# A change to a kernel

A Trainium2 kernel in raw Bass for eight cores. Each change is traced through the code before it is run; then its result is given, and at the end why.

## The inputs

From the reference program:

~~~python
kernel_name = 'mk_seq_preln_d1_jaxref_1024_773b11'
def setup_inputs(seed: int = 0):
    np.random.seed(seed)
    _w = jnp.asarray
    def _L0_attn_setup():
        import jax, jax.numpy as jnp
        import numpy as np
        key = jax.random.key(seed)
        ks = jax.random.split(key, 5)
        B, T, D = (4, 4096, 1024)
        x = jax.random.normal(ks[0], (B, T, D), dtype=jnp.float32)
        Wqkv = jax.random.normal(ks[1], (D, 3 * D), dtype=jnp.float32) * D ** (-0.5)
        bqkv = jax.random.normal(ks[2], (3 * D,), dtype=jnp.float32) * 0.02
        Wout = jax.random.normal(ks[3], (D, D), dtype=jnp.float32) * D ** (-0.5)
        bout = jax.random.normal(ks[4], (D,), dtype=jnp.float32) * 0.02
        return {'x': x, 'Wqkv': Wqkv, 'bqkv': bqkv, 'Wout': Wout, 'bout': bout}
    _L0_attn_in = _L0_attn_setup()
    def _L0_ffn_setup():
        import jax, jax.numpy as jnp
        import numpy as np
        LN_EPS = 1e-05
        def layer_norm(x, g, b):
            mu = jnp.mean(x, axis=-1, keepdims=True)
            var = jnp.mean(jnp.square(x - mu), axis=-1, keepdims=True)
            return (x - mu) * jax.lax.rsqrt(var + LN_EPS) * g + b
        def ternary_quant(w):
            scale = 1.0 / jnp.clip(jnp.mean(jnp.abs(w)), 1e-05)
            wq = jnp.clip(jnp.round(w * scale), -1.0, 1.0) / scale
            return w + jax.lax.stop_gradient(wq - w)
        key = jax.random.key(seed)
        ks = jax.random.split(key, 3)
        dim, hidden = (1024, 4096)
        B, S = (8, 1024)
        x = jax.random.normal(ks[0], (B, S, dim), dtype=jnp.float32)
        w1 = jax.random.normal(ks[1], (hidden, dim), dtype=jnp.float32) * 0.02
        w2 = jax.random.normal(ks[2], (dim, hidden), dtype=jnp.float32) * 0.02
        return {'x': x, 'ln1_g': jnp.ones((dim,), jnp.float32), 'ln1_b': jnp.zeros((dim,), jnp.float32), 'w1': w1, 'b1': jnp.zeros((hidden,), jnp.float32), 'ln2_g': jnp.ones((hidden,), jnp.float32), 'ln2_b': jnp.zeros((hidden,), jnp.float32), 'w2': w2, 'b2': jnp.zeros((dim,), jnp.float32)}
    _L0_ffn_in = _L0_ffn_setup()
    _d = {
        "L0_attn_x": _L0_attn_in["x"],
        "L0_attn_Wqkv": _L0_attn_in["Wqkv"],
        "L0_attn_bqkv": _L0_attn_in["bqkv"],
        "L0_attn_Wout": _L0_attn_in["Wout"],
        "L0_attn_bout": _L0_attn_in["bout"],
        "L0_ffn_ln1_g": _L0_ffn_in["ln1_g"],
        "L0_ffn_ln1_b": _L0_ffn_in["ln1_b"],
        "L0_ffn_w1": _L0_ffn_in["w1"],
        "L0_ffn_b1": _L0_ffn_in["b1"],
        "L0_ffn_ln2_g": _L0_ffn_in["ln2_g"],
        "L0_ffn_ln2_b": _L0_ffn_in["ln2_b"],
        "L0_ffn_w2": _L0_ffn_in["w2"],
        "L0_ffn_b2": _L0_ffn_in["b2"],
    }
    _x0 = _d["L0_attn_x"]
    _d["L0_attn_x"] = jax.random.normal(jax.random.fold_in(jax.random.key(seed), 1), (8, 4096, 1024), dtype=_x0.dtype)
    del _x0
    return _d
~~~

## The kernel

This version passes the check below. Parts that the changes do not touch are left out, as marked.

~~~python
import numpy as np
import ml_dtypes
from contextlib import ExitStack
from itertools import islice
import concourse.bass as bass
import concourse.mybir as mybir
from concourse.bass_utils import run_bass_kernel_spmd
F32 = mybir.dt.float32
BF16 = mybir.dt.bfloat16
FP8 = mybir.dt.float8e4
I8 = mybir.dt.int8
AF = mybir.ActivationFunctionType
ALU = mybir.AluOpType
AX = mybir.AxisListType
D = 1024
H = 4096
E3 = 3 * D
EPS = 1e-5
C_BQ = 0
C_G1 = 8
C_B1L = 16
# ... lines 22 to 24 left out
N_COLS = 120
# ... lines 26 to 33 left out
    def inc(self, inst, k=1):
        inst.then_inc(self.h, k)
        self.n += k
        return inst
def build_program(T):
    NT = T // 128
    NG = NT // 4
    nc = bass.Bass("TRN2", target_bir_lowering=False)
    x_d = nc.dram_tensor("x", [T, D], F32, kind="ExternalInput").ap()
    wqkv_d = nc.dram_tensor("wqkv", [D, E3], F32, kind="ExternalInput").ap()
    wout_d = nc.dram_tensor("wout", [D, D], F32, kind="ExternalInput").ap()
    w1t_d = nc.dram_tensor("w1t", [D, H], F32, kind="ExternalInput").ap()
    w2t_d = nc.dram_tensor("w2t", [H, D], F32, kind="ExternalInput").ap()
    cols_d = nc.dram_tensor("cols", [128, N_COLS], F32, kind="ExternalInput").ap()
    bkv_d = nc.dram_tensor("bkv", [1, 2 * D], F32, kind="ExternalInput").ap()
    bout_d = nc.dram_tensor("bout", [1, D], F32, kind="ExternalInput").ap()
# ... lines 50 to 56 stand in the diff
        sel_np[32 * j:32 * j + 2, 0:128] = 1.0
        sel_np[32 * j + 2:32 * j + 4, 128:256] = 1.0
# ... lines 59 to 62 left out
    with nc.sbuf_tensor("z1T", [128, 8 * T], BF16) as z1T:
        pass
    with nc.sbuf_tensor("hold_z", [128, 4 * T], F32) as hold_z:
# ... lines 66 to 73 left out
    identb = sb("identb", [128, 128], BF16)
    onesf = sb("onesf", [128, 128], F32)
    cols = sb("cols_sb", [128, N_COLS], F32)
    gb4 = sb("gb4", [128, 160], BF16)
    cst = sb("cst", [128, 4], F32)
    wpart = sb("wpart", [128, 64], F32)
    mc = sb("mc", [128, 12], F32)
    kvc = sb("kvc", [128, 16], F32)
    stA = sb("stA", [128, 64], F32)
    kst = sb("kst", [128, 12], F32)
    qst = sb("qst", [128, 16], F32)
    sB = sb("sB", [128, 64], F32)
# ... lines 86 to 92 left out
    with nc.sbuf_tensor("kb4", [128, 4 * D], F32) as kb4:
        pass
    wq = sbA("wq", [128, 8 * D], BF16)
    with nc.sbuf_tensor("hold_o", [128, 3 * D], F32) as hold_o:
# ... lines 97 to 100 left out
    with nc.sbuf_tensor("brow", [1, 2 * D], F32) as brow:
# ... lines 102 to 116 left out
    wst2 = sbB("wst2", [128, 3 * 512], F32)
# ... lines 118 to 122 left out
    z1 = sbB("z1", [128, 2 * D], BF16)
# ... lines 124 to 136 left out
    h4r = sbC("h4r", [128, 4 * 512], BF16)
# ... lines 138 to 143 left out
    tps = p1.enter_context(nc.psum_tensor("tps", [128, D], BF16))
    mis = p1.enter_context(nc.psum_tensor("mis", [128, 512], F32))
    kvps = [p1.enter_context(nc.psum_tensor(f"kvps{i}", [128, D], F32)) for i in range(3)]
# ... lines 147 to 151 left out
    with nc.psum_tensor("zt2", [128, 1024], BF16) as zt2:
# ... lines 153 to 158 left out
    with nc.psum_tensor("zt3", [128, 1024], BF16) as zt3:
# ... lines 160 to 163 left out
    y2x = p3.enter_context(nc.psum_tensor("y2x", [128, 512], F32))
    y2p = [p3.enter_context(nc.psum_tensor(f"y2p{i}", [128, D], F32)) for i in range(2)]
    p3.close()
    y1p = [y1p0, y1p1]
    def S(name):
# ... lines 169 to 175 stand in the diff
    kwl = [S(f"kwl{i}") for i in range(8)]
    vwl = [S(f"vwl{i}") for i in range(8)]
    wql = S("wql"); wol = [S(f"wol{i}") for i in range(2)]
    idl = S("idl"); coll = S("coll"); bkl = S("bkl"); bkm = S("bkm"); bkd = S("bkd"); boutl = S("boutl")
    b2l = S("b2l"); sell = S("sell")
    cini = S("cini"); gbd = S("gbd")
    bnd = S("bnd"); lsd = S("lsd"); h1d = S("h1d"); tpd = S("tpd"); hev = S("hev")
    kvm = S("kvm"); kve = S("kve"); knd = S("knd"); pd = S("pd"); acd = S("acd")
# ... lines 184 to 195 stand in the diff
             + [hold_o[:, q * D:(q + 1) * D] for q in range(3)]
             + [hold_z[:, (12 + q) * D:(13 + q) * D] for q in range(4)])
# ... lines 198 to 231 left out
    NH = N1H + 2 * 32
    halves = [list(range(3 * t, min(3 * t + 3, NH))) for t in range(NT)]
    assert 3 * (NT - 2) >= NH
# ... lines 235 to 240 left out
        c, qd = i // 4, i % 4
        return w1q[:, c * H + qd * 1024:c * H + (qd + 1) * 1024]
# ... lines 243 to 249 stand in the diff
            return w1_src(i)[:, hh * 512:(hh + 1) * 512]
        r, hh = (h - N1H) // 2, h % 2
        return w2_src(r)[:, hh * 512:(hh + 1) * 512]
# ... lines 253 to 258 left out
    def xslot(n):
        return xr[:, (n % 4) * D:(n % 4 + 1) * D]
    def x2slot(t):
        return x2r[:, (t % 4) * D:(t % 4 + 1) * D]
    def rows(dram, t):
        return dram[t * 128:(t + 1) * 128, :]
# ... lines 265 to 268 left out
    def qchunk(s, e):
        q4 = qT[:, :].rearrange("p (r k) -> p r k", r=4)
        if s % 2 == 0:
            return q4[:, e // 2, (e % 2) * 512:(e % 2 + 1) * 512]
        o = (e % 2) * 512 + (e // 2) * 128
        return q4[:, :, o:o + 128]
# ... lines 275 to 285 left out
    ZT, ZIN = 2, 3
    def zgroup(slot):
        return z1T[:, slot * 4096:(slot + 1) * 4096]
    def ztile(n):
        zg = zgroup(n // 4).rearrange("p (c t) -> p c t", c=8)
        return zg[:, :, (n % 4) * 128:(n % 4 + 1) * 128]
# ... lines 292 to 299 stand in the diff
    def w2blk(r, hh):
        o = hh * 16384 + r * 512
# ... lines 302 to 305 left out
    def s3d(st):
        return st[:, :].rearrange("p (r t) -> p r t", r=16)
    def left(p, r, u):
# ... lines 309 to 315 left out
        st = {3: s4t, 5: s1t, 6: s2t}[p]
# ... lines 317 to 339 left out
    def rd_of(g, p, u):
        return 14 * (g - 1) + pseq.index((p, u)) + 1
    def out_order(g):
        return [4 * g + i for i in ((0, 1, 2, 3) if g == 0 else (2, 3, 0, 1))]
    stores = [t for g in range(NG) for t in out_order(g)]
    with es, nc.Block() as block:
        @block.sync
# ... lines 347 to 366 stand in the diff
            sy.wait_ge(kwl[6].h, 16)
            load_x(3)
            for j in range(NT):
                sy.wait_ge(h1d.h, j + 1)
                if j < 4:
                    sy.wait_ge((vwl[1], vwl[3], vwl[5], vwl[7])[j].h, 16)
                load_x(j + 4)
                if j == 2:
                    sy.wait_ge(bkm.h, 2)
# ... lines 376 to 406 stand in the diff
        def _(gp):
            for c in range(8):
                kwl[c].inc(gp.dma_start(out=wkv[:, c * 2 * D:c * 2 * D + D],
                                        in_=wqkv_d[c * 128:(c + 1) * 128, D:2 * D]), 16)
            for c in range(8):
                vwl[c].inc(gp.dma_start(out=wkv[:, c * 2 * D + D:(c + 1) * 2 * D],
                                        in_=wqkv_d[c * 128:(c + 1) * 128, 2 * D:3 * D]), 16)
            acd.inc(gp.memset(acc[:, :], 0.0))
            def accumulate(u):
                gp.wait_ge(pd.h, u + 1)
                gp.wait_ge(acd.h, u + 1)
                acd.inc(gp.tensor_tensor(out=acc[:, :], in0=acc[:, :], in1=vbuf(u),
                                         op=ALU.add))
            for j in range(NT):
                if j >= 1:
                    accumulate(j - 1)
                if 22 <= j < 26:
                    gp.wait_ge(wca.h, held_done(j - 22))
# ... lines 425 to 427 left out
                if j == 29:
                    gp.wait_ge(wca.h, held_done(4, 5, 6))
# ... lines 430 to 433 left out
            gp.wait_ge(acd.h, NT + 1)
# ... lines 435 to 437 left out
            def xb(t):
                n = NT + t
                if t == 0:
                    gp.wait_ge(boutl.h, 16)
                gp.wait_ge(xl[n % 4].h, 16 * (n // 4 + 1))
                xbd.inc(gp.tensor_tensor(out=xslot(n), in0=xslot(n), in1=boutb[:, :],
                                         op=ALU.add))
            def norm_add(s, e):
                gp.wait_ge(qrd.h, 8 * s + e + 1)
                b = sq[:, (e % 2) * 512:(e % 2 + 1) * 512]
                if e == 0:
                    if s >= 1:
                        gp.wait_ge(qnm.h, s)
                    nad.inc(gp.tensor_copy(out=nacc[:, :], in_=b))
                else:
                    gp.wait_ge(nad.h, 8 * s + e)
# ... lines 454 to 460 left out
            for t in range(NT):
                s, i = t // 4, t % 4
                if t + 1 < NT:
                    xb(t + 1)
# ... lines 465 to 470 stand in the diff
                    gp.wait_ge(sqd.h, k + 1)
                    a = accq[:, (g % 2) * 512:(g % 2 + 1) * 512]
                    b = sqb[:, (m % 2) * 512:(m % 2 + 1) * 512]
                    if m == 0:
                        if g >= 2:
                            gp.wait_ge(smm.h, g - 1)
                        aqd.inc(gp.tensor_copy(out=a, in_=b))
                    else:
                        gp.wait_ge(aqd.h, k)
                        aqd.inc(gp.tensor_tensor(out=a, in0=a, in1=b, op=ALU.add))
                if g == 0:
                    gp.wait_ge(cbd.h, 2)
                for t in range(4) if g == 0 else ():
                    gp.wait_ge(x2l[t % 4].h, 16 * (t // 4 + 1))
# ... lines 485 to 487 left out
        def _(sc):
# ... lines 489 to 491 left out
            def ln_std(n, tile_scale, tile_bias):
                st = stA[:, (n % 4) * 16:(n % 4 + 1) * 16]
                sc.wait_ge(bnd.h, n + 1)
                lsd.inc(sc.activation(out=st[:, 14:15], in_=st[:, 13:14], func=AF.Sqrt,
                                      scale=tile_scale, bias=tile_bias))
            def wplace(i):
                return wslot(ring_of[i]) if i in ring_of else held_at[wseq[i][1]]
            def load_w(n):
                i = wload[n]
                kind, ch = wseq[i]
                src = w2_src(ch) if kind == "m2" else w1_src(ch)
# ... lines 503 to 506 left out
            def consume(i):
                kind, ch = wseq[i]
# ... lines 509 to 511 left out
                if kind in ("q1", "h1"):
                    r = round_no[i]
                    if r == 0:
                        sc.wait_ge(msc.h, 1)
# ... lines 516 to 521 left out
                else:
                    col = ch if kind == "m1" else 32 + ch
                    junk = wplace(i)
                    if i not in ring_of:
                        junk = jk[:, :]
                        sc.drain()
                    wca.inc(sc.activation(out=junk, in_=wplace(i), func=AF.Abs,
                                          accum_out=wpart[:, col:col + 1]))
                    if i not in ring_of:
                        sc.drain()
# ... lines 532 to 534 left out
            def h1_norm(n):
                st = stA[:, (n % 4) * 16:(n % 4 + 1) * 16]
                sc.wait_ge(rsd.h, n + 1)
                if n >= 2:
                    sc.wait_ge(tpd.h, n - 1)
                h1d.inc(sc.activation(out=h1[:, (n % 2) * D:(n % 2 + 1) * D], in_=xslot(n),
                                      func=AF.Identity, scale=st[:, 15:16],
                                      bias=st[:, 13:14]))
            def k_norm(j):
# ... lines 544 to 547 left out
                sc.drain()
# ... lines 549 to 570 left out
            for j in range(NK, NT):
                if NK < j < NT - 3:
                    ln_std(j + 3, 1.0, cst[:, 0:1])
                k_norm(j)
                if NK < j < NT - 3:
                    h1_norm(j + 3)
# ... lines 577 to 585 stand in the diff
                    sc.wait_ge(q2d.h, h - 1)
                k = 1 if h < N1H else 3
# ... lines 588 to 596 stand in the diff
                src = ps
                if s % 2 == 1:
# ... lines 599 to 606 stand in the diff
                    sc.wait_ge(nad.h, 8 * s + e - 1)
# ... lines 608 to 633 stand in the diff
            for h in range(3):
                load_w2(h)
            for e in range(7):
                q_chunk(0, e)
            for t in range(NT):
                s, i = t // 4, t % 4
                if t == 0:
# ... lines 641 to 667 stand in the diff
                if k >= 2:
                    sc.wait_ge(aqd.h, k - 1)
                sqd.inc(sc.activation(out=sqb[:, (m % 2) * 512:(m % 2 + 1) * 512],
                                      in_=h4r[:, (m % 4) * 512:(m % 4 + 1) * 512],
                                      func=AF.Square))
            def gelu(k):
                m = k % 32
                sc.wait_ge(y1d.h, k + 1)
                if k >= 4:
                    sc.wait_ge(asd.h, k - 3)
                gld.inc(sc.activation(out=h4r[:, (m % 4) * 512:(m % 4 + 1) * 512],
                                      in_=y1p[m % 2][:, :], func=AF.Gelu,
                                      scale=mc[:, 0:1],
                                      bias=cols[:, C_B1F + m:C_B1F + m + 1]))
            sc.wait_ge(atm.h, NT)
# ... lines 683 to 689 stand in the diff
                    if k >= 2:
                        gelu(k)
# ... lines 692 to 705 stand in the diff
        @block.tensor
        def _(te):
            def transposes(j):
# ... lines 709 to 712 left out
                for c in range(8):
                    mm = te.transpose(out=tps[:, c * 128:(c + 1) * 128],
                                      in_=hs[:, c * 128:(c + 1) * 128],
                                      identity=identb[:, :])
                tpd.inc(mm)
            def kv_part(j, v, c):
                ps = kvps[kv_pos[j, v] % 3]
                for hh in range(2):
                    w0 = c * 2 * D + v * D + hh * 512
                    mm = te.matmul(out=ps[:, hh * 512:(hh + 1) * 512],
# ... lines 723 to 726 left out
            def kv_mm(j, v):
# ... lines 728 to 730 left out
                for c in range(8):
                    mm = kv_part(j, v, c)
# ... lines 733 to 739 left out
            def bias_rows(v):
                for k in range(2):
                    o = v * D + k * 512
                    mm = te.matmul(out=kvps[1 + v][:, k * 512:(k + 1) * 512],
# ... lines 744 to 783 left out
            def q_mm(s, e):
# ... lines 785 to 789 left out
                if k in (8, 9):
                    te.wait_ge(qrd.h, k - 1)
                elif k >= 11:
                    te.wait_ge(qrd.h, k - 2)
                elif k in (6, 7):
                    te.wait_ge(qrd.h, k - 5)
                for c in range(8):
                    mm = te.matmul(out=qpsum(s, e),
# ... lines 798 to 801 left out
            def column_sums(r0, r1):
                if r0 == 0:
                    te.wait_ge(gbd.h, 1)
                    te.wait_ge(qrd.h, 8 * NG)
                for r in range(r0, r1, 4):
                    te.wait_ge(q2d.h, N1H + 2 * r + 8)
                    for hh in range(2):
                        for j in range(4):
                            mm = te.matmul(out=qps[hh][32 * j:32 * j + 32, :],
                                           lhsT=gb4[:, (r + j) * 4:(r + j) * 4 + 32],
                                           rhs=w2blk(r + j, hh),
                                           start=(r == 0), stop=(r == 28),
# ... lines 814 to 833 stand in the diff
                for k in range(4):
                    mm = te.matmul(out=mis[:, 16 + k:17 + k],
                                   lhsT=nacc[:, k * 128:(k + 1) * 128],
                                   rhs=onesf[:, 0:1], start=True, stop=True)
                qnm.inc(mm)
            def attn(s, i):
                t = 4 * s + i
                if t >= 2:
                    te.wait_ge(x2d.h, t - 1)
                if t == 0:
                    te.wait_ge(qrd.h, 6)
                for c in range(8):
                    if t == 0:
# ... lines 847 to 853 stand in the diff
                                       rhs=wout[:, c * D + hh * 512:c * D + (hh + 1) * 512],
                                       start=(c == 0), stop=(c == 7))
                atm.inc(mm)
# ... lines 857 to 859 left out
            te.wait_ge(msc.h, 2)
            for e in range(8):
                mm = te.matmul(out=mis[:, 8 + e:9 + e], lhsT=acc[:, e * 128:(e + 1) * 128],
                               rhs=onesf[:, 0:1], start=True, stop=True)
            kvf.inc(mm)
            q_mm(0, 6)
            q_mm(0, 7)
# ... lines 867 to 873 stand in the diff
                    if i == 0:
                        query_norms(s)
                    q_mm(s + 1, 2 * i + 1)
                elif i == 0:
                    column_sums(0, 4)
# ... lines 879 to 891 stand in the diff
                    te.wait_ge(rwd.h, 2)
                if k >= 2:
                    te.wait_ge(gld.h, k - 1)
                for c in range(8):
                    mm = te.matmul(out=y1p[m % 2][:, :],
                                   lhsT=w1q[:, c * H + m * 128:c * H + (m + 1) * 128],
                                   rhs=zmoving(ZT, c),
                                   start=(c == 0), stop=(c == 7))
                y1d.inc(mm)
            def product(g, p, u):
                if p == 1:
# ... lines 903 to 906 left out
                    te.wait_ge(h4d.h, 32 * g + 16)
                elif p == 2:
                    if g >= 2:
                        te.wait_ge(y2r.h, rd_of(g - 1, 3, u))
                    te.wait_ge(h4d.h, 32 * g + 32)
                elif p == 4 and u == 0:
                    te.wait_ge(asd.h, 32 * g + 32)
# ... lines 914 to 919 left out
                for r in range(16):
                    mm = te.matmul(out=pbank(p, u), lhsT=left(p, r, u), rhs=right(p, r),
# ... lines 922 to 924 left out
            def statistics(g):
                te.wait_ge(aqd.h, 32 * g + 32)
                te.wait_ge(asd.h, 32 * g + 32)
                for i in range(4):
# ... lines 929 to 931 left out
                    mm = te.matmul(out=mis[:, 28 + i:29 + i],
                                   lhsT=accq[:, (g % 2) * 512 + i * 128:(g % 2) * 512 + (i + 1) * 128],
                                   rhs=onesf[:, 0:1], start=True, stop=True)
                smm.inc(mm)
            def y2_mm(g, i):
# ... lines 937 to 941 left out
                for m in range(32):
# ... lines 943 to 949 stand in the diff
                                       rhs=w2blk(m, hh),
                                       start=(m == 0), stop=(m == 31))
                y2d.inc(mm)
            zround = [(1, 1), (2, 1), (4, 1), (6, 1)]
            for g in range(NG):
                for m in range(32):
                    y1_mm(g, m)
                    if g == 0 and m == 8:
                        te.wait_ge(x2d.h, NT)
                        te.wait_ge(sell.h, 16)
                        for part in range(2):
                            for hh in range(2):
                                mm = te.matmul(out=y2p[1 - part][:, hh * 512:(hh + 1) * 512],
# ... lines 963 to 965 left out
                            bcm.inc(mm)
# ... lines 967 to 972 left out
                for p, u in pseq:
                    product(g, p, u)
# ... lines 975 to 981 stand in the diff
            dv.memset(cst[:, 0:1], EPS)
            dv.memset(cst[:, 1:2], EPS * EPS)
            dv.memset(cst[:, 2:3], 0.0)
            cini.inc(dv.drain())
            def stats(n):
                st = stA[:, (n % 4) * 16:(n % 4 + 1) * 16]
                xs = xslot(n)
                dv.bn_stats(out=st[:, 0:6], in_=xs[:, 0:512])
                dv.bn_stats(out=st[:, 6:12], in_=xs[:, 512:1024])
                dv.drain()
                bnd.inc(dv.bn_aggr(out=st[:, 12:14], in_=st[:, 0:12]))
            def rstd(n):
                st = stA[:, (n % 4) * 16:(n % 4 + 1) * 16]
                dv.wait_ge(lsd.h, n + 1)
                dv.reciprocal(out=st[:, 15:16], in_=st[:, 14:15])
                dv.drain()
                rsd.inc(dv.tensor_scalar(out=st[:, 13:14], in0=st[:, 12:13],
                                         scalar1=st[:, 15:16], scalar2=-1.0,
                                         op0=ALU.mult, op1=ALU.mult))
# ... lines 1001 to 1038 left out
            def product(j):
# ... lines 1040 to 1042 left out
                dv.drain()
# ... lines 1044 to 1046 left out
            def means(j):
                for w, at, last in ((0, STEP_M1, m1_last), (1, STEP_M2, m2_last)):
                    if j == at:
                        dv.wait_ge(wca.h, last + 1)
                        mrd.inc(dv.reduce_sum(out=mc[:, 8 + w:9 + w],
                                              in_=wpart[:, 32 * w:32 * w + 32], axis=AX.X))
                    if j == at + 2 or (j == NT and at + 2 == NT):
# ... lines 1054 to 1057 left out
                        dv.drain()
                        msc.inc(dv.reciprocal(out=mc[:, 2 * w + 1:2 * w + 2],
                                              in_=mc[:, 2 * w:2 * w + 1]))
                        dv.drain()
# ... lines 1062 to 1083 left out
            for j in range(NK, NT):
# ... lines 1085 to 1098 left out
                if j == 4:
# ... lines 1100 to 1102 left out
                    for k0, c0 in ((0, C_G2), (2, C_B2L)):
                        src = cols[:, c0:c0 + 32]
                        dv.tensor_copy(out=g3[:, :, k0], in_=src)
                        dv.drain()
                        last = dv.tensor_tensor(out=g3[:, :, k0 + 1], in0=src,
                                                in1=g3[:, :, k0], op=ALU.subtract)
                    gbd.inc(last)
            evac_v(NT - 1)
            product(NT - 1)
            for i in of_step[NT - 1]:
# ... lines 1113 to 1118 stand in the diff
                    dv.wait_ge(kvm.h, 2 * NT)
                q2d.inc(dv.tensor_scalar(out=half_dst(h),
# ... lines 1121 to 1123 left out
            def residual(s, i):
                t = 4 * s + i
                dv.wait_ge(atm.h, t + 1)
                dv.wait_ge(xbd.h, t + 1)
# ... lines 1128 to 1131 left out
                dv.drain()
            def weight_sum(p, q):
# ... lines 1134 to 1137 left out
                last = dv.tensor_tensor(out=out[:, f], in0=in0[:, f], in1=in1[:, f],
                                        saturate=False, op=ALU.subtract)
                if q == 3:
                    td.inc(last)
                    dv.drain()
# ... lines 1143 to 1155 left out
            dv.drain()
# ... lines 1157 to 1162 left out
            dv.drain()
# ... lines 1164 to 1169 left out
            for t in range(NT):
                s, i = t // 4, t % 4
                if i == 0:
# ... lines 1173 to 1177 left out
                    dv.drain()
# ... lines 1179 to 1182 left out
                                               in_=qps[hh][:, :]))
                residual(s, i)
# ... lines 1185 to 1194 stand in the diff
                    weight_sum(5, 1)
            def h4_chunk(g, m):
                k = 32 * g + m
                a = accs[:, (g % 2) * 512:(g % 2 + 1) * 512]
                hr = h4r[:, (m % 4) * 512:(m % 4 + 1) * 512]
                dv.wait_ge(gld.h, k + 1)
                if m == 0 and g >= 1:
                    dv.wait_ge(y2d.h, y2_done(g - 1))
                h4d.inc(dv.tensor_scalar(out=h4T[:, m * 512:(m + 1) * 512], in0=hr,
                                         scalar1=cols[:, C_G2 + m:C_G2 + m + 1],
                                         scalar2=None, op0=ALU.mult))
                first = 3 if g == 0 else 0
                src = a if m <= first else y2x[:, :]
                dst = a if m < first or m == 31 else y2x[:, :]
# ... lines 1209 to 1215 stand in the diff
                    asd.inc(dv.tensor_copy(out=dst, in_=hr))
                else:
                    asd.inc(dv.tensor_tensor(out=dst, in0=src, in1=hr, op=ALU.add))
            def tail(g, i):
                t = 4 * g + i
                sv = sB[:, (g % 2) * 32:(g % 2 + 1) * 32]
                xs = x2slot(t)
# ... lines 1223 to 1226 left out
                dv.drain()
# ... lines 1228 to 1230 left out
            def moments(g):
# ... lines 1232 to 1237 left out
                dv.drain()
                dv.tensor_tensor(out=sv[:, 8:12], in0=sv[:, 0:4], in1=sv[:, 0:4],
                                 op=ALU.mult)
                dv.drain()
                vr2.inc(dv.tensor_tensor(out=sv[:, 12:16], in0=sv[:, 4:8], in1=sv[:, 8:12],
                                         op=ALU.subtract))
            def factors(g):
# ... lines 1245 to 1247 left out
                dv.drain()
# ... lines 1249 to 1252 left out
                dv.drain()
            def constants(g, i):
                t = 4 * g + i
                xs = x2slot(t)
# ... lines 1257 to 1259 left out
                dv.drain()
                dv.tensor_tensor(out=xs, in0=xs, in1=beta2b[:, :], op=ALU.add)
                dv.drain()
            def add_product(g, p, u):
                dv.wait_ge(y2d.h, y2_done(g - 1) + pseq.index((p, u)) + 1)
                for i, hh in reads[p, u]:
# ... lines 1266 to 1268 left out
                    xs = x2slot(i)[:, hh * 512:(hh + 1) * 512]
                    last = dv.scalar_tensor_tensor(
# ... lines 1271 to 1274 left out
                if p in (7, 3):
                    od.inc(dv.drain())
                else:
                    dv.drain()
            for g in range(NG):
                for m in range(32):
# ... lines 1281 to 1283 left out
                    if g == 0 and m == 9:
# ... lines 1285 to 1290 left out
                        cbd.inc(dv.scalar_tensor_tensor(out=beta2b[:, :], in0=y2p[0][:, :],
                                                        scalar=mc[:, 2:3], in1=beta2b[:, :],
                                                        op0=ALU.mult, op1=ALU.add))
                if g == 0:
                    dv.drain()
                    for q in range(3):
                        weight_sum(7, q)
# ... lines 1298 to 1303 stand in the diff
                    tail(0, 1)
                    weight_sum(6, 3)
# ... lines 1306 to 1311 left out
                dv.drain()
                ssd.inc(dv.tensor_tensor(out=s3d(s1t), in0=hq(0, 1), in1=hq(1, 1), op=ALU.add))
                dv.drain()
# ... lines 1315 to 1335 left out
def _shard_inputs(inputs):
# ... lines 1337 to 1342 left out
    cols = np.concatenate(
# ... lines 1344 to 1363 left out
    T = per_core[0]["x"].shape[0]
# ... lines 1365 to 1367 left out
~~~

## The check

Each version is built for the chip and then run in the instruction-level simulator with its race detector on. The run must end, and the outputs must be finite and agree with the reference within bounds. A version can fail by a data race, a semaphore race, a deadlock, NaN or inf, wrong values, a read of memory that it has not written, or a refusal by the build. The simulator fills memory that was never written with NaN and refuses most reads of bytes that still belong to an earlier tile.

## Change 1, to the kernel above

~~~diff
--- before.py
+++ after.py
@@ -50,7 +50,6 @@
     b2_d = nc.dram_tensor("b2", [1, D], F32, kind="ExternalInput").ap()
     out_d = nc.dram_tensor("out", [T, D], F32, kind="ExternalOutput").ap()
     x2_d = nc.dram_tensor("x2scr", [T, D], F32, kind="Internal").ap()
-    zs_d = nc.dram_tensor("zscr", [T, D], BF16, kind="Internal").ap()
     ident_d = nc.inline_tensor(np.eye(128, dtype=np.float32).astype(ml_dtypes.bfloat16))
     sel_np = np.zeros((128, 256), np.float32)
     for j in range(4):
@@ -169,7 +168,7 @@
         return Sem(nc, es, name)
     xl = [S(f"xl{i}") for i in range(4)]
     wl = [S(f"wl{i}") for i in range(4)]
-    w2l = [S(f"w2l{i}") for i in range(3)]
+    w2l = [S(f"w2l{i}") for i in range(7)]
     x2s = [S(f"x2s{i}") for i in range(4)]
     x2l = [S(f"x2l{i}") for i in range(4)]
     ost = [S(f"ost{i}") for i in range(4)]
@@ -184,12 +183,12 @@
     wca = S("wca"); mrd = S("mrd"); mmm = S("mmm"); msc = S("msc"); q1d = S("q1d")
     kvf = S("kvf"); q0e = S("q0e"); wsd = S("wsd")
     qmm = S("qmm"); qrd = S("qrd"); nad = S("nad"); qnm = S("qnm"); qns = S("qns")
-    atm = S("atm"); xbd = S("xbd"); x2d = S("x2d"); rsd = S("rsd"); r2d = S("r2d"); z1d = S("z1d")
+    atm = S("atm"); xbd = S("xbd"); x2d = S("x2d"); rsd = S("rsd"); r2d = S("r2d"); qev = S("qev")
     q2d = S("q2d")
     y1d = S("y1d"); gld = S("gld"); sqd = S("sqd"); aqd = S("aqd"); h4d = S("h4d"); asd = S("asd")
     smm = S("smm"); vr2 = S("vr2"); sd2 = S("sd2"); y2d = S("y2d"); od = S("od")
-    zst = [S(f"zst{i}") for i in range(2)]
-    zld = S("zld"); ztd = S("ztd"); zad = S("zad")
+    xnl = [S(f"xnl{i}") for i in range(2)]
+    gsd = S("gsd"); grd = S("grd"); znd = S("znd"); ztd = S("ztd"); zad = S("zad")
     td = S("td"); ssd = S("ssd"); y2r = S("y2r")
     xb2 = S("xb2"); csm = S("csm"); rwd = S("rwd"); bcm = S("bcm"); cbd = S("cbd")
     holds = ([kb4[:, q * D:(q + 1) * D] for q in range(4)]
@@ -243,7 +242,10 @@
     def wslot(s):
         return wst[:, s * 1024:(s + 1) * 1024]
     def w2slot(h):
-        return wst2[:, (h % 3) * 512:(h % 3 + 1) * 512]
+        r = h % 7
+        if r < 3:
+            return wst2[:, r * 512:(r + 1) * 512]
+        return hold_z[:, (r - 3) * 512:(r - 2) * 512]
     def half_src(h):
         if h < N1H:
             i, hh = NQ1 + h // 2, h % 2
@@ -292,8 +294,16 @@
     def zblock(n, c):
         o = (n // 4) * 4096 + c * 512 + (n % 4) * 128
         return z1T[:, o:o + 128]
-    def ztok(i, c):
-        o = ZIN * 4096 + i * D + c * 128
+    def xnslot(n):
+        o = ZIN * 2048 + (n % 2) * D
+        return hold_z[:, o:o + D]
+    def zrow(n):
+        src = z1 if n < 4 else h4r
+        return src[:, (n % 2) * D:(n % 2 + 1) * D]
+    def zbank(n):
+        return zt2 if n < 4 else zt3
+    def zcol(n, c):
+        o = ZT * 4096 + c * 512 + (n % 4) * 128
         return z1T[:, o:o + 128]
     def zmoving(slot, c):
         return z1T[:, slot * 4096 + c * 512:slot * 4096 + (c + 1) * 512]
@@ -347,20 +357,15 @@
         def _(sy):
             def load_x(n):
                 xl[n % 4].inc(sy.dma_start(out=xslot(n), in_=rows(x_d, n % NT)), 16)
-            def store_z(t):
-                sy.wait_ge(z1d.h, t + 1)
-                zst[t % 2].inc(sy.dma_start(out=rows(zs_d, t),
-                                            in_=z1[:, (t % 2) * D:(t % 2 + 1) * D]), 16)
-            def load_z(g):
-                for k in range(2):
-                    sy.wait_ge(zst[k].h, 16 * (2 * g + 2))
-                if g == 0:
+            def store_x2(t):
+                sy.wait_ge(x2d.h, t + 1)
+                x2s[t % 4].inc(sy.dma_start(out=rows(x2_d, t), in_=xslot(NT + t)), 16)
+            def load_xn(n):
+                if n < 2:
                     sy.wait_ge(qmm.h, 8 * (ZIN + 1))
                 else:
-                    sy.wait_ge(ztd.h, 4 * g)
-                zld.inc(sy.dma_start(
-                    out=zgroup(ZIN).rearrange("p (i d) -> p i d", i=4),
-                    in_=zs_d[g * 512:(g + 1) * 512, :].rearrange("(i p) d -> p i d", p=128)), 16)
+                    sy.wait_ge(znd.h, n - 1)
+                xnl[n % 2].inc(sy.dma_start(out=xnslot(n), in_=rows(x2_d, n)), 16)
             load_x(0)
             load_x(1)
             load_x(2)
@@ -376,31 +381,42 @@
                     sy.wait_ge(vwl[6].h, 16)
                     for n in range(4):
                         wl[n].inc(sy.dma_start(out=wslot(n), in_=w1_src(wseq[n][1])), 16)
-            for t in range(NT - 4):
-                store_z(t)
-                sy.wait_ge(x2s[t % 4].h, 16 * (t // 4 + 1))
-                load_x(NT + t + 4)
-                if t == 16:
-                    load_z(0)
-            for t in range(NT - 4, NT):
-                store_z(t)
+            for t in range(NT):
+                store_x2(t)
+                if t + 4 < NT:
+                    sy.wait_ge(x2s[t % 4].h, 16 * (t // 4 + 1))
+                    sy.wait_ge(bnd.h, NT + t + 1)
+                    load_x(NT + t + 4)
+                if t == 20:
+                    load_xn(0)
+                    load_xn(1)
+                if t in (28, 29):
+                    load_xn(t - 26)
             for k in range(4):
                 sy.wait_ge(x2s[k].h, 16 * (NT // 4))
+            load_xn(4)
+            load_xn(5)
+            sy.wait_ge(bnd.h, 2 * NT)
             for t in range(4):
                 x2l[t].inc(sy.dma_start(out=x2slot(t), in_=rows(x2_d, t)), 16)
-            for k in range(2):
-                sy.wait_ge(zst[k].h, 16 * (NT // 2))
+            sy.wait_ge(ztd.h, 4)
             sell.inc(sy.dma_start(out=selb[:, :], in_=sel_d.ap()), 16)
             b2l.inc(sy.dma_start(out=beta2b[:, :], in_=b2_d.broadcast_to([128, D])), 16)
-            load_z(1)
             for k, t in enumerate(stores):
+                g = k // 4
+                if g >= 1 and k % 4 == 0 and g + 1 < NG:
+                    load_xn(4 * g + 6)
+                    load_xn(4 * g + 7)
                 sy.wait_ge(od.h, k + 1)
                 ost[t % 4].inc(sy.dma_start(out=rows(out_d, t), in_=x2slot(t)), 16)
                 if t + 4 < NT:
                     sy.wait_ge(ost[t % 4].h, 16 * (t // 4 + 1))
                     x2l[t % 4].inc(sy.dma_start(out=x2slot(t), in_=rows(x2_d, t + 4)), 16)
-                if k % 4 == 3 and k // 4 + 2 < NG:
-                    load_z(k // 4 + 2)
+                if g == 0:
+                    load_xn(6 + k)
+                elif k % 4 == 3 and g + 2 < NG:
+                    load_xn(4 * g + 8)
+                    load_xn(4 * g + 9)
             for k in range(4):
                 sy.wait_ge(ost[k].h, 16 * (NT // 4))
         @block.gpsimd
@@ -465,6 +481,7 @@
                 if s + 1 < NG:
                     norm_add(s + 1, 2 * i)
                     norm_add(s + 1, 2 * i + 1)
+            gp.wait_ge(xbd.h, NT)
             for g in range(NG):
                 for m in range(32):
                     k = 32 * g + m
@@ -577,9 +594,9 @@
                 for i in of_step[j]:
                     consume(i)
             def load_w2(h):
-                w2l[h % 3].inc(sc.dma_start(out=w2slot(h), in_=half_src(h)), 16)
+                w2l[h % 7].inc(sc.dma_start(out=w2slot(h), in_=half_src(h)), 16)
             def round2(h):
-                sc.wait_ge(w2l[h % 3].h, 16 * (h // 3 + 1))
+                sc.wait_ge(w2l[h % 7].h, 16 * (h // 7 + 1))
                 if h == N1H:
                     sc.wait_ge(msc.h, 2)
                 if h >= 2:
@@ -588,9 +605,9 @@
                 r2d.inc(sc.activation(out=r82[:, (h % 2) * 512:(h % 2 + 1) * 512],
                                       in_=w2slot(h), func=AF.Identity,
                                       scale=mc[:, k:k + 1], bias=cst[:, 2:3]))
-                if h >= 1 and h + 2 < NH:
+                if h >= 1 and h + 6 < NH:
                     sc.wait_ge(r2d.h, h)
-                    load_w2(h + 2)
+                    load_w2(h + 6)
             def q_chunk(s, e):
                 sc.wait_ge(qmm.h, 8 * s + e + 1)
                 ps = qpsum(s, e)
@@ -599,8 +616,8 @@
                     src = ps.rearrange("p (r k) -> p r k", r=4)
                 if s >= 1:
                     sc.wait_ge(atm.h, 4 * (s - 1) + e // 2 + 1)
-                    sc.activation(out=qchunk(s, e), in_=src, func=AF.Identity,
-                                  bias=cols[:, C_BQ + e:C_BQ + e + 1])
+                    qev.inc(sc.activation(out=qchunk(s, e), in_=src, func=AF.Identity,
+                                          bias=cols[:, C_BQ + e:C_BQ + e + 1]))
                 else:
                     sc.wait_ge(q0e.h, e + 1)
                 if s >= 1 or e >= 2:
@@ -608,26 +625,37 @@
                 qrd.inc(sc.activation(out=sq[:, (e % 2) * 512:(e % 2 + 1) * 512],
                                       in_=ps, func=AF.Square,
                                       bias=cols[:, C_BQ + e:C_BQ + e + 1]))
-            def z1_norm(t):
-                st = stA[:, (t % 4) * 16:(t % 4 + 1) * 16]
-                sc.wait_ge(rsd.h, NT + t + 1)
-                if t == 0:
+            def z_std(s):
+                if s == 0:
+                    sc.wait_ge(msc.h, 2)
+                sc.wait_ge(bnd.h, NT + 4 * s + 4)
+                var = sB[:, 8 * s:8 * s + 8].rearrange("p (t k) -> p t k", k=2)[:, :, 1]
+                gsd.inc(sc.activation(out=wpart[:, 4 * s:4 * s + 4], in_=var, func=AF.Sqrt,
+                                      scale=1.0 + EPS, bias=cst[:, 1:2]))
+            def z_norm(n):
+                g = n // 4
+                sc.wait_ge(xnl[n % 2].h, 16 * (n // 2 + 1))
+                sc.wait_ge(grd.h, g + 1)
+                if n == 0:
                     sc.wait_ge(knd.h, NT)
-                if t >= 2:
-                    sc.wait_ge(zst[t % 2].h, 16 * (t // 2))
-                z1d.inc(sc.activation(out=z1[:, (t % 2) * D:(t % 2 + 1) * D],
-                                      in_=xslot(NT + t), func=AF.Identity,
-                                      scale=st[:, 15:16], bias=st[:, 13:14]))
-            def z_evac(g, n, src):
-                sc.wait_ge(ztd.h, 4 * g + n + 1)
-                for c in (2 * n, 2 * n + 1):
-                    zad.inc(sc.activation(out=zmoving(ZT, c),
-                                          in_=src[:, (c % 2) * 512:(c % 2 + 1) * 512],
-                                          func=AF.Identity,
-                                          scale=cols[:, C_G1 + c:C_G1 + c + 1],
-                                          bias=cols[:, C_B1L + c:C_B1L + c + 1]))
-            def store_x2(t):
-                x2s[t % 4].inc(sc.dma_start(out=rows(x2_d, t), in_=xslot(NT + t)), 16)
+                if n % 4 >= 2:
+                    sc.wait_ge(ztd.h, n - 1)
+                elif g >= 1:
+                    sc.wait_ge(asd.h, 32 * g)
+                    sc.wait_ge(h4d.h, 32 * g)
+                    sc.wait_ge(sqd.h, 32 * g)
+                znd.inc(sc.activation(out=zrow(n), in_=xnslot(n), func=AF.Identity,
+                                      scale=wpart[:, n:n + 1],
+                                      bias=wpart[:, 32 + n:33 + n]))
+            def z_evac(n):
+                sc.wait_ge(ztd.h, n + 1)
+                src = zbank(n)
+                for c in range(8):
+                    last = sc.activation(out=zcol(n, c), in_=src[:, c * 128:(c + 1) * 128],
+                                         func=AF.Identity,
+                                         scale=cols[:, C_G1 + c:C_G1 + c + 1],
+                                         bias=cols[:, C_B1L + c:C_B1L + c + 1])
+                zad.inc(last)
             sc.wait_ge(wca.h, NW)
             sc.wait_ge(q1d.h, NQ1)
             boutl.inc(sc.dma_start(out=boutb[:, :], in_=bout_d.broadcast_to([128, D])), 16)
@@ -641,27 +669,30 @@
                     q_chunk(0, 7)
                 elif (t - 1) // 4 + 1 < NG:
                     q_chunk((t - 1) // 4 + 1, 2 * ((t - 1) % 4) + 1)
-                if t >= 1:
-                    ln_std(NT + t - 1, 1.0 + EPS, cst[:, 1:2])
-                    store_x2(t - 1)
+                if t == 0:
+                    for h in range(3, 7):
+                        load_w2(h)
                 for h in halves[t][:1]:
-                    round2(h)
-                if t >= 1:
-                    z1_norm(t - 1)
-                for h in halves[t][1:2]:
                     round2(h)
                 if i == 0:
                     sc.wait_ge(qnm.h, s + 1)
                     qns.inc(sc.activation(out=qst[:, (s % 2) * 8:(s % 2) * 8 + 4],
                                           in_=mis[:, 16:20], func=AF.Sqrt))
+                    if s >= 1:
+                        z_std(s - 1)
                 if s + 1 < NG:
                     q_chunk(s + 1, 2 * i)
-                for h in halves[t][2:]:
+                elif i == 0:
+                    z_norm(0)
+                    z_norm(1)
+                elif i < 3:
+                    z_evac(i - 1)
+                    z_norm(i + 1)
+                else:
+                    z_evac(2)
+                    z_evac(3)
+                for h in halves[t][1:]:
                     round2(h)
-                if s + 1 == NG:
-                    z_evac(0, i, zt2)
-            ln_std(2 * NT - 1, 1.0 + EPS, cst[:, 1:2])
-            store_x2(NT - 1)
             def square(k):
                 m = k % 32
                 sc.wait_ge(gld.h, k + 1)
@@ -683,7 +714,6 @@
             sc.wait_ge(msc.h, 1)
             for k in range(2):
                 gelu(k)
-            z1_norm(NT - 1)
             for g in range(NG):
                 for m in range(32):
                     k = 32 * g + m
@@ -692,14 +722,22 @@
                     if m >= 1:
                         square(k - 1)
                 square(32 * g + 31)
+                n = 4 * g + 4
                 if g + 1 < NG:
-                    z_evac(g + 1, 0, zt3)
+                    z_norm(n)
+                    z_norm(n + 1)
+                    z_evac(n)
+                    z_norm(n + 2)
                 sv = sB[:, (g % 2) * 32:(g % 2 + 1) * 32]
                 sc.wait_ge(vr2.h, g + 1)
                 sd2.inc(sc.activation(out=sv[:, 16:20], in_=sv[:, 12:16], func=AF.Sqrt))
                 if g + 1 < NG:
-                    for n in range(1, 4):
-                        z_evac(g + 1, n, zt3)
+                    if g == 0:
+                        z_std(NG - 1)
+                    z_evac(n + 1)
+                    z_norm(n + 3)
+                    z_evac(n + 2)
+                    z_evac(n + 3)
                     sc.drain()
                     sc.activation(out=kst[:, 0:1], in_=cst[:, 2:3], func=AF.Gelu,
                                   bias=cst[:, 2:3])
@@ -814,20 +852,19 @@
                                            tile_position=(0, 32 * j), skip_group_check=True)
                 if r1 == 32:
                     csm.inc(mm)
-            def z_transposes(g, n, dst):
+            def z_transposes(n):
+                te.wait_ge(znd.h, n + 1)
                 if n == 0:
-                    te.wait_ge(zld.h, 16 * (g + 1))
-                if g == 0 and n == 0:
                     te.wait_ge(qrd.h, 8 * NG)
-                if n >= 1:
-                    te.wait_ge(zad.h, 8 * g + 2 * n)
-                elif g >= 1:
-                    te.wait_ge(gld.h, 32 * g)
-                for c in (2 * n, 2 * n + 1):
-                    for i in range(4):
-                        o = (c % 2) * 512 + i * 128
-                        mm = te.transpose(out=dst[:, o:o + 128], in_=ztok(i, c),
-                                          identity=identb[:, :])
+                else:
+                    te.wait_ge(zad.h, n)
+                if n >= 4 and n % 4 == 0:
+                    te.wait_ge(gld.h, 8 * n)
+                zs, dst = zrow(n), zbank(n)
+                for c in range(8):
+                    mm = te.transpose(out=dst[:, c * 128:(c + 1) * 128],
+                                      in_=zs[:, c * 128:(c + 1) * 128],
+                                      identity=identb[:, :])
                 ztd.inc(mm)
             def query_norms(s):
                 te.wait_ge(nad.h, 8 * s + 8)
@@ -847,7 +884,7 @@
                         te.wait_ge(wsd.h, c + 1)
                         te.wait_ge(q0e.h, c + 1)
                     elif i == 0:
-                        te.wait_ge(qrd.h, 8 * s + c + 1)
+                        te.wait_ge(qev.h, 8 * (s - 1) + c + 1)
                     for hh in range(2):
                         mm = te.matmul(out=patt[t % 2][:, hh * 512:(hh + 1) * 512],
                                        lhsT=qblock(s, c, i),
@@ -867,7 +904,9 @@
             for t in range(NT):
                 s, i = t // 4, t % 4
                 if t == NT - 1:
+                    z_transposes(2)
                     column_sums(24, 32)
+                    z_transposes(3)
                 attn(s, i)
                 if s + 1 < NG:
                     q_mm(s + 1, 2 * i)
@@ -879,13 +918,12 @@
                     query_norms(s)
                     column_sums(4, 8)
                 elif t < NT - 1:
+                    z_transposes(i - 1)
                     column_sums(8 * i, 8 * i + 8)
-                if s + 1 == NG:
-                    z_transposes(0, i, zt2)
             def y1_mm(g, m):
                 k = 32 * g + m
                 if m == 0:
-                    te.wait_ge(zad.h, 8 * g + 8)
+                    te.wait_ge(zad.h, 4 * g + 4)
                 if k == 0:
                     te.wait_ge(q1d.h, NQ1)
                     te.wait_ge(q2d.h, N1H)
@@ -943,7 +981,7 @@
                     if i == 0:
                         te.wait_ge(h4d.h, 32 * g + m + 1)
                     if m == 16:
-                        z_transposes(1, i, zt3)
+                        z_transposes(4 + i)
                     for hh in range(2):
                         mm = te.matmul(out=y2p[t % 2][:, hh * 512:(hh + 1) * 512],
                                        lhsT=h4T[:, m * 512 + i * 128:m * 512 + (i + 1) * 128],
@@ -975,7 +1013,7 @@
                     if (p, u) == (2, 0):
                         statistics(g)
                     if (p, u) in zround and g + 1 < NG:
-                        z_transposes(g + 1, zround.index((p, u)), zt3)
+                        z_transposes(4 * g + 4 + zround.index((p, u)))
         @block.vector
         def _(dv):
             dv.memset(onesf[:, :], 1.0)
@@ -1113,6 +1151,22 @@
                 if i in round_no:
                     clip1(wseq[i][1])
             means(NT)
+            def stats_x2(t):
+                st = stA[:, (t % 4) * 16:(t % 4 + 1) * 16]
+                xs = xslot(NT + t)
+                dv.bn_stats(out=st[:, 0:6], in_=xs[:, 0:512])
+                dv.bn_stats(out=st[:, 6:12], in_=xs[:, 512:1024])
+                dv.drain()
+                bnd.inc(dv.bn_aggr(out=sB[:, 2 * t:2 * t + 2], in_=st[:, 0:12]))
+            def z_factors(s):
+                dv.wait_ge(gsd.h, s + 1)
+                r = wpart[:, 4 * s:4 * s + 4]
+                mean = sB[:, 8 * s:8 * s + 8].rearrange("p (t k) -> p t k", k=2)[:, :, 0]
+                dv.reciprocal(out=r, in_=r)
+                dv.drain()
+                grd.inc(dv.scalar_tensor_tensor(out=wpart[:, 32 + 4 * s:36 + 4 * s], in0=mean,
+                                                scalar=-1.0, in1=r, op0=ALU.mult,
+                                                op1=ALU.mult))
             def clip2(h):
                 dv.wait_ge(r2d.h, h + 1)
                 if h == N1H:
@@ -1185,10 +1239,11 @@
                 if i > 0:
                     for h in halves[t][:2]:
                         clip2(h)
-                stats(NT + t)
+                stats_x2(t)
                 for h in halves[t][2:]:
                     clip2(h)
-                rstd(NT + t)
+                if i == 1 and s >= 1:
+                    z_factors(s - 1)
                 if t == NT - 2:
                     weight_sum(5, 0)
                 if t == NT - 1:
@@ -1209,7 +1264,7 @@
                 if m >= 1:
                     dv.wait_ge(asd.h, k)
                 if g == 0 and m == first:
-                    dv.wait_ge(zad.h, 8)
+                    dv.wait_ge(zad.h, 4)
                 if m == 31 and g >= 2:
                     dv.wait_ge(smm.h, g - 1)
                 if m == 0:
@@ -1298,6 +1353,7 @@
                     moments(0)
                     weight_sum(7, 3)
                     factors(0)
+                    z_factors(NG - 1)
                     tail(0, 0)
                     for q in range(3):
                         weight_sum(6, q)
~~~

### Trace

1. The hunks in order, with T=4096, NT=32, NG=8.
- `zs_d` goes.
- `w2l` grows from 3 to 7 semaphores; `z1d`, `zst`, `zld` go; `qev`, `xnl[2]`, `gsd`, `grd`, `znd` arrive.
- `w2slot` gains four halves in `hold_z[:, 0:2048]`.
- `ztok` becomes `xnslot` (fp32, `hold_z` 6144 to 8191), `zrow` (`z1` or `h4r`), `zbank` (`zt2`/`zt3`) and `zcol`.
- Sync: `store_x2` moves here and `load_xn` replaces `load_z`.
- GpSimd: a wait on `xbd` of NT.
- Scalar: `round2` gets a depth of 7; `qev`, `z_std`, `z_norm` and a per-tile `z_evac` arrive, with a new order in phase 2 and in the group loop.
- Tensor: `z_transposes(n)` works per token tile; `attn` waits on `qev`; `zad` counts shrink to 4 per group.
- Vector: `stats_x2` into `sB`, `z_factors` into `wpart`, and `zad` 4 in `h4_chunk`.

2. w2 ring. `hold_z` 0 to 2047 in fp32 covers the bytes of z1T slot 0, which `q_mm(0, e)` reads. Can loads 3 to 6 overwrite it early? They are issued at t=0 after `q_chunk(0, 7)`, whose `sc.wait_ge(qmm.h, 8*s+e+1)` is 8, so all eight products of group 0 are done. Next, `round2(1)` waits `r2d` 1 and loads half 7 into slot 0, which half 0 used. `round2(7)` waits `w2l[0]` at 32. One transfer is in flight per semaphore. This closes.

3. x2 stores and reloads. `store_x2(t)` waits `x2d` t+1. The reload of the slot waits both `x2s[t % 4]` and `bnd` NT+t+1. `stats_x2` drains its two `bn_stats` before the `bn_aggr` that increments `bnd`, so both readers have finished. For t=0: `x2d` 1, `x2s[0]` 16, `bnd` 33, then load 36. This closes.

4. Statistics storage. `stats_x2(t)` writes `sB` columns 2t and 2t+1, the last being 62 and 63. `moments(0)` uses the half 0 to 31 while group 7's values sit in 56 to 63. `moments(1)` uses 32 to 63, but comes after `z_factors(7)` on the same engine. `wpart` is rewritten only after `sc.wait_ge(msc.h, 2)`, which follows both `reduce_sum` reads. `z_factors(s)` waits `gsd` s+1 and drains between the reciprocal and the product. The names and the 4-column shapes agree. This closes.

5. `qev`. It increments on the `qchunk` activation for s≥1, so q_chunk(1,0) gives 1 and q_chunk(7,7) gives 56. `attn(7,0)`, c=7, waits 8·6+8=56. The counts agree.

6. Phase 2 tail, t=28 to 31.
- Sync issued `load_xn(0)` and `load_xn(1)` at t=20, with `qmm` 32 needed; rows 0 and 1 had been stored and waited for.
- Scalar at t=28 runs `z_norm(0)` and `z_norm(1)`; `grd` 1 came from `z_factors(0)` at t=5.
- Tensor at t=29 runs `z_transposes(0)`. Scalar then evacuates tile 0 and runs `z_norm(2)`, needing `xnl[0]` 32 from `load_xn(2)`. Sync issues that after `store_x2(28)`, which needs `residual(28)` only.
- At t=30, `z_transposes(1)`, `z_evac(1)` and `z_norm(3)` follow. At t=31, `z_transposes(2)` needs `znd` 3 and `zad` 2, both earlier on Scalar.
- `z_transposes(3)` needs `zad` 3, which `z_evac(2)` gives once `ztd` is 3.

No cycle appears here. `z_evac` increments `zad` only on its last activation; the Trainium skill's PSUM page calls the ScalarE queue strict FIFO.

7. Entry to phase 3. Sync waits all `x2s`, then `load_xn(4)` needs `znd` 3 and `load_xn(5)` needs `znd` 4; both were met. It then waits `bnd` 64 and `ztd` 4, and loads `selb` and `beta2b`. It enters `for k, t in enumerate(stores)`. At this point `xnslot` has received n=0 to 5, so `xnl[0]` and `xnl[1]` can reach 48 each.

8. Scalar, group g=0, n=4, after `square(31)`. `z_norm(4)` waits `xnl[0]` at 16·(4//2+1)=48, which is available; `z_norm(5)` waits `xnl[1]` at 48, available. Their `asd`, `h4d` and `sqd` waits of 32 come from the finished group. `z_evac(4)` waits `ztd` 5, given by `z_transposes(4)` inside `y2_mm(0, 0)`. Next on the same queue is `z_norm(n + 2)`, i.e. `z_norm(6)`, which waits `xnl[0]` at 16·(6//2+1)=64. Who issues the fourth transfer on `xnl[0]`?

9. That transfer is `load_xn(6)`. In the store loop at k=0, g is 0, so the early branch `if g >= 1 and k % 4 == 0` is skipped. The order is `sy.wait_ge(od.h, k + 1)`, the store, the `ost` wait, the `x2l` load, and only then `if g == 0: load_xn(6 + k)`. So `load_xn(6)` is behind `od` 1.

10. What produces `od` 1? Group 0's stores are tiles 0 to 3, matched to `tail(0, i)`. The only printed increment, `od.inc(dv.drain())` in `add_product`, belongs to g≥1. The lines of `tail` that would increment `od` are left out, but Vector's printed order for g=0 is `moments(0)`, `weight_sum(7, 3)`, `factors(0)`, `z_factors(NG - 1)`, then `tail(0, 0)`.

11. `z_factors(7)` begins with `dv.wait_ge(gsd.h, s + 1)`, i.e. 8. Phase 2 ran `z_std(s - 1)` at t=4, 8, ..., 28, giving seven increments. The eighth is `z_std(NG - 1)`, placed on Scalar under `if g == 0` after the `vr2` wait and `sd2`, hence after `z_norm(6)`. The cycle is: `z_norm(6)` needs `xnl[0]` 64; that needs `load_xn(6)`; that needs `od` 1; that needs `tail(0, 0)`; that needs `gsd` 8; that needs Scalar past `z_norm(6)`. Scalar's `sd2` lies behind the same block.

12. Could another path raise one of these? `gsd` is incremented only in `z_std`, and `xnl` only in `load_xn`. `od` before `tail(0, 0)` would let sync store a tile that is not yet complete, and nothing printed does so. For g≥1 the loads 4g+6 and 4g+7 are issued before the `od` wait, so later groups lack this cycle; group 0 does not get that far.

13. Remaining places. The `xbd` wait on GpSimd is met by the 32 `xb` calls. `gelu(0)` no longer follows a wait on `bnd` 64 on Scalar; whether `h4r` or `sqb` shares bytes with phase 2 buffers depends on allocation lines left out, so that stays an unproved possibility. `zt3` is guarded by `gld` 8n=32 for n=4.

14. Ranking: the wait cycle among Scalar, sync and Vector in group 0 holds on every schedule. An aliasing race at the start of phase 3 is only possible. The forecast is that the run stops in group 0, with Scalar in `z_norm(6)`, sync at `od` 1 and Vector at or before `gsd` 8.

Verdict before the run: it deadlocks (chance of passing: 3 in 100).

### Result

The version deadlocked.

~~~text
DeadlockException: Deadlock detected!
simulate(): machine quiescent with 5 timeline(s) still parked — deadlock:
  Core 0: SP waits for DVE, DVE waits for ACT, ACT waits for SP.
  Core 0: SP is stuck at I-299 (EventSemaphore, just before kernel.py:411): od (Sem196) is 0 and must be >= 1. DVE I-14060 (TensorScalarPtr, kernel.py:1283) would add 1, but comes 14 instructions after I-14046, where DVE is stuck; 31 more instructions would add to it.
  Core 0: DVE is stuck at I-14046 (EventSemaphore, just before kernel.py:1302): sd2 (Sem194) is 0 and must be >= 1. ACT I-3319 (Activation, kernel.py:733) would add 1, but comes 5 instructions after I-3314, where ACT is stuck; 7 more instructions would add to it.
  Core 0: ACT is stuck at I-3314 (EventSemaphore, just before kernel.py:647): xnl0 (Sem197) is 48 and must be >= 64. SP I-304 (DMACopy, kernel.py:368) would add 16, but comes 5 instructions after I-299, where SP is stuck; 12 more instructions would add to it.
  Core 0: PL is stuck at I-973 (EventSemaphore, just before kernel.py:494): sqd (Sem188) is 32 and must be >= 33. ACT I-3363 (Activation, kernel.py:701) would add 1, but comes 49 instructions after I-3314, where ACT is stuck; 223 more instructions would add to it.
  Core 0: PE is stuck at I-8371 (EventSemaphore, just before kernel.py:986): od (Sem196) is 0 and must be >= 1. DVE I-14060 (TensorScalarPtr, kernel.py:1283) would add 1, but comes 14 instructions after I-14046, where DVE is stuck; 31 more instructions would add to it.
~~~

## Trying a fix

Step 11 found this cycle: ACT waits xnl0 64 with 48, SP waits od 1, and DVE waits sd2 1, the wait just ahead of gsd 8. Loads 6 and 7 must precede the od wait, as groups from 1 on already do, while sd2 and z_std keep their places.

~~~diff
--- before.py
+++ after.py
@@ -405,5 +405,5 @@
             for k, t in enumerate(stores):
                 g = k // 4
-                if g >= 1 and k % 4 == 0 and g + 1 < NG:
+                if k % 4 == 0 and g + 1 < NG:
                     load_xn(4 * g + 6)
                     load_xn(4 * g + 7)
@@ -413,7 +413,5 @@
                     sy.wait_ge(ost[t % 4].h, 16 * (t // 4 + 1))
                     x2l[t % 4].inc(sy.dma_start(out=x2slot(t), in_=rows(x2_d, t + 4)), 16)
-                if g == 0:
-                    load_xn(6 + k)
-                elif k % 4 == 3 and g + 2 < NG:
+                if k % 4 == 3 and g + 2 < NG:
                     load_xn(4 * g + 8)
                     load_xn(4 * g + 9)
~~~

load_xn(6) and load_xn(7) need only znd 5 and 6, from z_norm(4) and z_norm(5), which precede the block. Loads 8 and 9 follow od 4 and need znd 7 and 8. Each tile from 6 to 31 is loaded once, in order, so the xnl counts hold. The deadlock may have hidden a race at the start of phase 3, where the left-out allocations decide; that is the main risk. Chance of passing: 80 in 100.

The patched version passed the check.

The run confirms that the ring is gone and shows no race in the simulator; the patched version was not run on a chip. The patch cures the fault. "Loads 6 and 7 must precede the od wait" is true of load 6 alone: `z_norm(7)` follows `z_std(NG - 1)`, so od 1 does not need load 7. Load 8 now waits for od 4 instead of od 3.

## Why change 1 failed

The rule comes from the code and the message: each queue executes its waits in order, so a transfer must not stand behind a wait whose increment needs that transfer's own consumer. Before the change `load_z(1)` stood ahead of the store loop and fetched all four tiles of group 1 at once, so no load that Scalar needed in group 0 stood behind an `od` wait on the sync queue. The Trainium skill's page on debugging hangs lists unsatisfiable semaphore waits as a usual cause of hangs, so a chip should hang on this ring too.

The trace in hindsight. The forecast of a deadlock was right. Steps 8 to 11 decided it.

Step 11 makes `gsd` 8 the link and step 14 puts Vector "at or before `gsd` 8"; the message shows an earlier wait, on `sd2`, behind the same Scalar block. Step 11 did note that `sd2` lies there, so the ring is the same.

Step 12 holds, though its claim about `od` before `tail(0, 0)` had to lean on the left-out lines of `tail`. The message bears it out: `od` had not risen at all.

Step 13's byte-sharing doubt rested on left-out allocation lines; the patched version keeps those lines, and its pass reported no such race in the simulator.

To carry over. When loads in a store loop move relative to its completion wait, recount for the first group which transfer each consumer needs and check that it is issued before the wait that the consumer itself must satisfy.
